# Low-part key subtraction moved from the vector engine to GpSimd, with the GpSimd set-up work for each batch and the start of the expert phase reordered

A Trainium2 kernel in raw Bass, reviewed for correctness before it was run.

## The reference

~~~python
import numpy as np
import jax
import jax.numpy as jnp
def _softmax(x, axis=-1):
    return jax.nn.softmax(x, axis=axis)
def _gelu(x):
    return jax.nn.gelu(x, approximate=True)
def _silu(x):
    return jax.nn.silu(x)
def _sigmoid(x):
    return jax.nn.sigmoid(x)
def _layernorm(x, axis=-1, eps=1e-05):
    m = jnp.mean(x, axis=axis, keepdims=True)
    v = jnp.var(x, axis=axis, keepdims=True)
    return (x - m) / jnp.sqrt(v + eps)
def _scatter_add(tgt, idx, src, axis=0):
    return tgt.at[idx].add(src)
def _segment_sum(src, seg, n):
    return jax.ops.segment_sum(src, seg, n)
kernel_name = 'mk_adaln_d1_jaxref_r8_361d2b'
def setup_inputs(seed: int=0):
    np.random.seed(seed)
    _w = jnp.asarray
    def _L0_attn_setup():
        import jax, jax.numpy as jnp
        import numpy as np
        import math
        B, T, E = (2, 256, 256)
        G, QPG, D = (4, 4, 128)
        def sinusoidal_pe(t, d, dtype):
            pos = jnp.arange(t, dtype=jnp.float32)[:, None]
            i = jnp.arange(0, d, 2, dtype=jnp.float32)
            inv_freq = jnp.exp(-(jnp.log(10000.0) * i / d))
            ang = pos * inv_freq
            pe = jnp.zeros((t, d), dtype=jnp.float32)
            pe = pe.at[:, 0::2].set(jnp.sin(ang)).at[:, 1::2].set(jnp.cos(ang))
            return pe.astype(dtype)
        key = jax.random.key(seed)
        ks = jax.random.split(key, 6)
        s = lambda fan_in: 1.0 / math.sqrt(fan_in)
        return {'x': jax.random.normal(ks[0], (B, T, E), dtype=jnp.float32), 'wq': jax.random.uniform(ks[1], (E, G * QPG * D), jnp.float32, -s(E), s(E)), 'bq': jax.random.uniform(ks[2], (G * QPG * D,), jnp.float32, -s(E), s(E)), 'wkv': jax.random.uniform(ks[3], (E, 2 * G * D), jnp.float32, -s(E), s(E)), 'bkv': jax.random.uniform(ks[4], (2 * G * D,), jnp.float32, -s(E), s(E)), 'wo': jax.random.uniform(ks[5], (G * QPG * D, E), jnp.float32, -s(G * QPG * D), s(G * QPG * D))}
    _L0_attn_in = _L0_attn_setup()
    def _L0_ffn_setup():
        import jax, jax.numpy as jnp
        import numpy as np
        NUM_EXPERTS_PER_TOK = 2
        key = jax.random.key(seed)
        k1, k2, k3, k4 = jax.random.split(key, 4)
        B, S, D, O, E = (4, 256, 256, 256, 8)
        x = jax.random.normal(k1, (B, S, D), dtype=jnp.float32)
        gate_w = jax.random.normal(k2, (E, D), dtype=jnp.float32) * (1.0 / np.sqrt(D))
        expert_w = jax.random.normal(k3, (E, O, D), dtype=jnp.float32) * (1.0 / np.sqrt(D))
        expert_b = jax.random.normal(k4, (E, O), dtype=jnp.float32) * 0.01
        return {'x': x, 'gate_w': gate_w, 'expert_w': expert_w, 'expert_b': expert_b}
    _L0_ffn_in = _L0_ffn_setup()
    _L0_c = _w((lambda *s: np.random.randn(*s).astype(np.float32) * 0.05)(2, 256))
    _L0_wmod = _w((lambda *s: np.random.randn(*s).astype(np.float32) * 0.05)(256, 6 * 256) * 256 ** (-0.5))
    _d = {'L0_attn_x': _L0_attn_in['x'], 'L0_attn_wq': _L0_attn_in['wq'], 'L0_attn_bq': _L0_attn_in['bq'], 'L0_attn_wkv': _L0_attn_in['wkv'], 'L0_attn_bkv': _L0_attn_in['bkv'], 'L0_attn_wo': _L0_attn_in['wo'], 'L0_ffn_gate_w': _L0_ffn_in['gate_w'], 'L0_ffn_expert_w': _L0_ffn_in['expert_w'], 'L0_ffn_expert_b': _L0_ffn_in['expert_b'], 'L0_c': _L0_c, 'L0_wmod': _L0_wmod}
    _x0 = _d['L0_attn_x']
    _d['L0_attn_x'] = jax.random.normal(jax.random.fold_in(jax.random.key(seed), 1), (2, 1024, 256), dtype=_x0.dtype)
    del _x0
    return _d
def reference(L0_attn_x, L0_attn_wq, L0_attn_bq, L0_attn_wkv, L0_attn_bkv, L0_attn_wo, L0_ffn_gate_w, L0_ffn_expert_w, L0_ffn_expert_b, L0_c, L0_wmod):
    def _L0_attn_ref(x, wq, bq, wkv, bkv, wo):
        import jax, jax.numpy as jnp
        import numpy as np
        import math
        B, T, E = (2, 256, 256)
        G, QPG, D = (4, 4, 128)
        def sinusoidal_pe(t, d, dtype):
            pos = jnp.arange(t, dtype=jnp.float32)[:, None]
            i = jnp.arange(0, d, 2, dtype=jnp.float32)
            inv_freq = jnp.exp(-(jnp.log(10000.0) * i / d))
            ang = pos * inv_freq
            pe = jnp.zeros((t, d), dtype=jnp.float32)
            pe = pe.at[:, 0::2].set(jnp.sin(ang)).at[:, 1::2].set(jnp.cos(ang))
            return pe.astype(dtype)
        b, t, e = x.shape
        q = (x @ wq + bq).reshape(b, t, G, QPG, D).transpose(0, 2, 3, 1, 4)
        kv = (x @ wkv + bkv).reshape(b, t, G, 1, 2 * D).transpose(0, 2, 3, 1, 4)
        k, v = (kv[..., :D], kv[..., D:])
        pe = sinusoidal_pe(t, D, x.dtype)
        q = q + pe
        k = k + pe
        scores = jnp.einsum('bgqtd,bgksd->bgqts', q, k) / math.sqrt(D)
        causal = jnp.tril(jnp.ones((t, t), dtype=bool))
        scores = jnp.where(causal, scores, -jnp.inf)
        probs = jax.nn.softmax(scores, axis=-1)
        out = jnp.einsum('bgqts,bgksd->btgqd', probs, v).reshape(b, t, G * QPG * D)
        return out @ wo
    def _L0_ffn_ref(x, gate_w, expert_w, expert_b):
        import jax, jax.numpy as jnp
        import numpy as np
        NUM_EXPERTS_PER_TOK = 2
        B, S, D = x.shape
        xf = x.reshape(B * S, D)
        gate_logits = xf @ gate_w.T
        top_vals, top_idx = jax.lax.top_k(gate_logits, NUM_EXPERTS_PER_TOK)
        w = jax.nn.softmax(top_vals.astype(jnp.float32), axis=-1).astype(x.dtype)
        y_all = jnp.einsum('td,eod->teo', xf, expert_w) + expert_b[None, :, :]
        y_sel = jnp.take_along_axis(y_all, top_idx[:, :, None], axis=1)
        out = jnp.sum(y_sel * w[:, :, None], axis=1)
        return out.reshape(B, S, -1)
    x = L0_attn_x
    mod = (_silu(L0_c) @ L0_wmod).reshape(L0_c.shape[0], 6, 1, -1)
    sa, ca, ga, sb, cb, gb = (mod[:, 0], mod[:, 1], mod[:, 2], mod[:, 3], mod[:, 4], mod[:, 5])
    ga = (2 * (ga >= 0) - 1) * jnp.maximum(jnp.abs(ga), 0.25)
    gb = (2 * (gb >= 0) - 1) * jnp.maximum(jnp.abs(gb), 0.25)
    h = _layernorm(x, axis=-1) * (1 + ca) + sa
    x = x + ga * _L0_attn_ref(h, L0_attn_wq, L0_attn_bq, L0_attn_wkv, L0_attn_bkv, L0_attn_wo)
    h = _layernorm(x, axis=-1) * (1 + cb) + sb
    x = x + gb * _L0_ffn_ref(h, L0_ffn_gate_w, L0_ffn_expert_w, L0_ffn_expert_b)
    return x
_drawn_inputs = setup_inputs
def setup_inputs(seed=0):
    import zlib
    import numpy as np
    out = dict(_drawn_inputs(seed))
    spreads = {}
    factors = {'L0_attn_wq': 6.173,
     'L0_attn_bq': 8.0,
     'L0_attn_wkv': 3.393,
     'L0_attn_bkv': 5.693,
     'L0_attn_wo': 3.031,
     'L0_ffn_expert_b': 38.134}
    for name, (base, spread) in spreads.items():
        noise = np.random.default_rng([zlib.crc32(name.encode()), seed]).standard_normal(out[name].shape)
        drawn = base * np.exp(spread * noise) if base else spread * noise
        out[name] = jnp.asarray(drawn.astype(out[name].dtype))
    for name, factor in factors.items():
        out[name] = (out[name] * factor).astype(out[name].dtype)
    return out
~~~

## The kernel before

This version passed the check below.

Parts that the change does not touch are left out, as marked.

~~~python
from contextlib import ExitStack
import numpy as np
import concourse.bass as bass
from concourse import mybir
F32 = mybir.dt.float32
F32R = mybir.dt.float32r
BF16 = mybir.dt.bfloat16
U32 = mybir.dt.uint32
ALU = mybir.AluOpType
ACT = mybir.ActivationFunctionType
AXIS_X = mybir.AxisListType.X
P = 128
B, T, E = 2, 1024, 256
G, QPG, D = 4, 4, 128
HEADS = G * QPG
KE = E // P
NT = T // P
CH = 512
NC = T // CH
TPC = CH // P
EXPERTS, O = 8, 256
EPS = 1e-5
SCALE = float(1.0 / np.sqrt(np.float32(D)))
MASKED = -3.0e38
FREE = 2
MIX = [0, 2, 1, 3, 4, 5, 6, 7]
BANK_READ = [max(MIX.index(2 * i), MIX.index(2 * i + 1)) + 1 for i in range(EXPERTS // 2)]
SA, CA, GA, SB, CB, GB = range(6)
STEPS = [(c, j) for c in range(NC) for j in range((c + 1) * TPC)]
NS = len(STEPS)
PT = 3
LAG = 2
LAST_STEP = [max(q for q in range(NS) if STEPS[q][0] == c) for c in range(NC)]
SECOND_HIDDEN = [0, 2, 4, 6]
FIRST_KEYS = 3
FIRST_TURN = 2
PIECES = []
# ... lines 38 to 45 left out
FIRST_PIECE = [next(q for q in range(NS) if PIECES[q][0] == i) for i in range(NT)]
# ... lines 47 to 51 left out
PROBS = prob_offset(NT)
# ... lines 53 to 62 left out
def adaln_block(nc, x, wq, bq, wkv, bkv, wo, gate_w, expert_w, expert_b, c_in, wmod, out):
    ctx = ExitStack()
    with ctx:
        def sem(name):
            return ctx.enter_context(nc.semaphore(name))
# ... lines 68 to 81 left out
        kv_at = here()
        k_hi = sb("k_hi", [P, G, T], F32R)
        k_lo = sb("k_lo", [P, G, T], F32R)
        v_hi = sb("v_hi", [P, NT, G, D], F32R)
        v_lo = sb("v_lo", [P, NT, G, D], F32R)
# ... lines 87 to 181 left out
        ps_s = ctx.enter_context(nc.psum_tensor("ps_s", [P, 2, T], F32))
        ps_t = ctx.enter_context(nc.psum_tensor("ps_t", [P, 2, CH], F32))
        ps_o = ctx.enter_context(nc.psum_tensor("ps_o", [P, CH], F32))
        ps_m = ctx.enter_context(nc.psum_tensor("ps_m", [P, CH], F32))
        def kv_bank(u):
            return ps_s[:, (u % 4) // 2, (u % 2) * CH:(u % 2 + 1) * CH]
        def raw_of(u):
            return raw[:, (u if u < G * NC else u + 1) % 2, :]
        x_in = [sem(f"x_in{i}") for i in range(NC + B - 1)]
# ... lines 191 to 200 left out
        wkv_hi_set, wkv_lo_set = sem("wkv_hi_set"), sem("wkv_lo_set")
        kv_mm, kv_raw, kv_hi, k_cut, v_cut = sem("kv_mm"), sem("kv_raw"), sem("kv_hi"), sem("k_cut"), sem("v_cut")
        shift_set = sem("shift_set")
        acc_zero = sem("acc_zero")
# ... lines 205 to 239 left out
        def _(sp):
            sp.dma_start(c_rows[:, :], c_in).then_inc(c_in_set, 16)
            for c in range(NC):
                tiles = slice(c * TPC, (c + 1) * TPC)
                sp.dma_start(xs[:, tiles, :], x_tiles[:, tiles, :]).then_inc(x_in[c], 16)
            sp.dma_start(wkv_raw[:, :, :, :, :].rearrange("p k g two d -> p k (g two d)"), wkv_v).then_inc(wkv_in, 16)
# ... lines 246 to 248 left out
            for b in range(1, B):
                tiles = slice(b * NT, (b + 1) * NT)
                sp.dma_start(xs[:, tiles, :], x_tiles[:, tiles, :]).then_inc(x_in[NC + b - 1], 16)
            def load_head(n, r, g):
# ... lines 253 to 295 left out
        def _(pool):
            pool.memset(ident[:, :], 0.0).then_inc(pool_step, 1)
            pool.memset(ident_bf[:, :], 0.0).then_inc(pool_step, 1)
            pool.memset(mask_bf[:, :], 0.0).then_inc(pool_step, 1)
            pool.wait_ge(pool_step, 3)
            pool.affine_select(out=ident[:, :], in_=ident[:, :], compare_op=ALU.not_equal, fill=1.0, base=0,
                               pattern=[[-1, P]], channel_multiplier=1).then_inc(const_set, 1)
            pool.affine_select(out=ident_bf[:, :], in_=ident_bf[:, :], compare_op=ALU.not_equal, fill=1.0, base=0,
                               pattern=[[-1, P]], channel_multiplier=1).then_inc(const_set, 1)
            pool.affine_select(out=mask_bf[:, :], in_=mask_bf[:, :], compare_op=ALU.is_ge, fill=MASKED, base=0,
                               pattern=[[-1, P]], channel_multiplier=1).then_inc(const_set, 1)
            pool.memset(ones_row[:, :], 1.0).then_inc(const_set, 1)
            pool.memset(neg_half[:, :], -0.5).then_inc(const_set, 1)
            pool.iota(iota8[:, :], pattern=[[1, EXPERTS]], base=0, channel_multiplier=0,
                      allow_small_or_imprecise_dtypes=True).then_inc(const_set, 1)
            for z in (pz_hi, pz_lo):
                pool.memset(z[:, :].bitcast(F32), 0.0).then_inc(const_set, 1)
            pool.wait_ge(const_set, 5)
            def inverse_deviations(lo, hi, count):
                pool.wait_ge(var_set, count)
                pool.tensor_tensor(rstd[:, lo:hi], var_eps[:, lo:hi], neg_half[:, lo:hi],
                                   ALU.pow).then_inc(rstd_set, 1)
            for c in range(NC):
                inverse_deviations(c * TPC, (c + 1) * TPC, c + 1)
            def cut_wkv(b):
                for i, (hi, lo) in enumerate(((wk_hi, wk_lo), (wv_hi, wv_lo))):
                    for k in range(KE):
                        pool.wait_ge(wkv_hi_set, 4 * b + 2 * i + k + 1)
                        pool.tensor_tensor(lo[:, k, :, :], wkv_raw[:, k, :, i, :], hi[:, k, :, :].bitcast(F32),
                                           ALU.subtract).then_inc(wkv_lo_set, 1)
            def clear_sums(b):
                pool.wait_ge(ht_mm[b], NC * KE)
                pool.memset(acc[:, b * NT:(b + 1) * NT, :], 0.0).then_inc(acc_zero, 1)
            def values_lo(b):
                for j in range(NT):
                    pool.wait_ge(kv_hi, 16 * b + G * NC + j + 1)
                    pool.tensor_tensor(v_lo[:, j, :, :].rearrange("p g d -> p (g d)"), raw_of(G * NC + j),
                                       v_hi[:, j, :, :].rearrange("p g d -> p (g d)").bitcast(F32),
                                       ALU.subtract).then_inc(v_cut, 1)
            def second_hidden_lo():
                for u in range(NC * KE):
                    c, k = divmod(u, KE)
                    part = slice(T + c * CH, T + (c + 1) * CH)
                    pool.wait_ge(ht_hi[1], u + 1)
                    pool.tensor_tensor(h_lo[:, k, part], h1_raw[:, u % 2, :], h_hi[:, k, part].bitcast(F32),
                                       ALU.subtract).then_inc(ht_lo[1], 1)
            def cut_wq(n, par):
                pool.wait_ge(wq_in, (n + 1) * 16)
                if not (isinstance(n, int) and n < 2):
                    pool.wait_ge(q_mm, n * NC - 2)
                pool.sem_inc(seen_pool, 1)
                pool.tensor_scalar(wq_hi[par][:, :, :], wq_raw[:, :, :], 1.0, 1.0, ALU.mult, ALU.mult).then_inc(w_step, 1)
                pool.wait_ge(w_step, n * 2 + 1)
                pool.tensor_tensor(wq_lo[par][:, :, :], wq_raw[:, :, :], wq_hi[par][:, :, :].bitcast(F32),
                                   ALU.subtract).then_inc(wq_cut, 1)
            def cut_wo(n, par):
                pool.wait_ge(wo_in, (n + 1) * 16)
                if not (isinstance(n, int) and n < 2):
                    pool.wait_ge(y_mm, n * 4 - 4)
                pool.sem_inc(seen_pool, 1)
                pool.tensor_scalar(wo_hi[par][:, :], wo_raw[:, :], 1.0, 1.0, ALU.mult, ALU.mult).then_inc(w_step, 1)
                pool.wait_ge(w_step, n * 2 + 2)
                pool.tensor_tensor(wo_lo[par][:, :], wo_raw[:, :], wo_hi[par][:, :].bitcast(F32),
                                   ALU.subtract).then_inc(wo_cut, 1)
            for b in range(B):
                cut_wkv(b)
                cut_wq(b * HEADS, 0)
                cut_wo(b * HEADS, 0)
                cut_wq(b * HEADS + 1, 1)
                if b == 0:
                    pool.wait_ge(xn_set, NT)
                    inverse_deviations(0, NT, NC + 1)
                values_lo(b)
                clear_sums(b)
                cut_wo(b * HEADS + 1, 1)
                if b == 0:
                    second_hidden_lo()
                for g in range(2, G):
                    cut_wq(b * HEADS + g, g % 2)
                    cut_wo(b * HEADS + g, g % 2)
                with pool.Fori(1, QPG) as r:
                    for g in range(G):
                        cut_wq(r * G + (b * HEADS + g), g % 2)
                        cut_wo(r * G + (b * HEADS + g), g % 2)
            def row(n):
                return acc[:, bass.ds(n, 1), :].rearrange("p n e -> p (n e)")
            def residual(n, b):
                pool.tensor_tensor(row(n), row(n), gmod[:, b, 0, :], ALU.mult).then_inc(xga_set, 1)
                pool.wait_ge(xga_set, n + 1)
                pool.sem_inc(seen_pool, 1)
                pool.tensor_tensor(row(n), row(n), x_again[:, bass.ds(n, 1), :].rearrange("p n e -> p (n e)"),
                                   ALU.add).then_inc(x1_set, 1)
            def inverse_deviation(n, par):
                pool.wait_ge(ve2_set, n + 1)
                pool.tensor_tensor(rs2[:, par, :], ve2[:, par, :], neg_half[:, 0:1], ALU.pow).then_inc(rs2_set, 1)
            def hidden_lo(n, par):
                pool.wait_ge(h2_hi_set, n + 1)
                pool.tensor_tensor(h2_lo[par][:, :, :], h2[:, par, :, :], h2_hi[par][:, :, :].bitcast(F32),
                                   ALU.subtract).then_inc(h2_lo_set, 1)
            def finish(n, b, par, use):
                pool.wait_ge(out_done[par], use * 16 + 16)
                pool.wait_ge(mixed, (n + 2) * EXPERTS)
                pool.tensor_tensor(y_sum[:, par, :], y_even[:, par, :], y_odd[:, par, :], ALU.add).then_inc(ysum_set, 1)
                pool.wait_ge(ysum_set, n + (FREE + 1))
                pool.tensor_tensor(y_sum[:, par, :], y_sum[:, par, :], gmod[:, b, 1, :], ALU.mult).then_inc(ysc_set, 1)
# ... lines 401 to 438 left out
        def _(pe):
# ... lines 440 to 460 left out
            def turn_normalised(u):
                c, k = divmod(u, KE)
                pe.wait_ge(xn_set, TPC * (c + 1))
                if u >= 2:
# ... lines 465 to 469 left out
            def turn_second(u):
                c, k = divmod(u, KE)
                pe.wait_ge(xn1_set, TPC * (c + 1))
                if u == 1:
# ... lines 474 to 491 left out
            def queries(n, par, b, c):
                pe.wait_ge(wq_cut, n + 1)
                tokens = slice(b * T + c * CH, b * T + (c + 1) * CH)
                for k in range(KE):
                    last = product(ps_m[:, :], (wq_hi[par][:, k, :], wq_lo[par][:, k, :]),
                                   (h_hi[:, k, tokens], h_lo[:, k, tokens]), k == 0, k == KE - 1)
                last.then_inc(q_mm, 1)
            def score_piece(n, par, g, q, first):
# ... lines 500 to 502 left out
                if q == FIRST_PIECE[i] and not (first and i < 2):
                    pe.wait_ge(exp_set, n * NT + (i - 1))
                rows = slice(i * P, (i + 1) * P)
                col = score_offset(i) + c0
                keys = slice(c0, c0 + w)
                last = product(ps_s[:, i % 2, col:col + w], (q_hi[par][:, rows], q_lo[par][:, rows]),
                               (k_hi[:, g, keys], k_lo[:, g, keys]), True, not ends)
                if ends:
                    diag = score_offset(i) + i * P
# ... lines 512 to 539 left out
            def project(n, par, c, pair):
# ... lines 541 to 544 left out
                for i in range(2):
                    rows = slice((2 * pair + i) * P, (2 * pair + i + 1) * P)
                    last = product(ps_m[:, i * E:(i + 1) * E], (o_hi[c][:, rows], o_lo[c][:, rows]),
                                   (wo_hi[par][:, :], wo_lo[par][:, :]), True, True)
                last.then_inc(y_mm, 1)
            def turn_weights(u):
                e2, k = divmod(u, KE)
                if u == 0:
                    pe.wait_ge(we_in, 16)
# ... lines 554 to 585 left out
            def frame(n, l, b):
# ... lines 587 to 591 left out
                for q in range(NS):
# ... lines 593 to 617 left out
                    if first and q in SECOND_HIDDEN:
                        turn_second(SECOND_HIDDEN.index(q))
                    if b == 0 and l + 1 == HEADS and FIRST_KEYS <= q < FIRST_KEYS + G * NC:
                        keys(1, q - FIRST_KEYS)
                    if q == 7:
                        if prev:
# ... lines 624 to 645 left out
            def keys(b, u):
                c, g = divmod(u, G)
                if u == 0:
                    pe.wait_ge(wkv_lo_set, 4 * b + 2)
# ... lines 650 to 653 left out
                if u >= 4:
                    pe.wait_ge(kv_raw, 16 * b + u - 3)
                tokens = slice(b * T + c * CH, b * T + (c + 1) * CH)
                for k in range(KE):
                    last = product(kv_bank(u), (wk_hi[:, k, g, :], wk_lo[:, k, g, :]),
# ... lines 659 to 675 left out
            for b in range(B):
# ... lines 677 to 700 left out
                queries(n0, 0, b, 1)
                pe.wait_ge(k_cut, G * NC * (b + 1))
                for q in range(NS):
                    score_piece(n0, 0, 0, q, b == 0)
# ... lines 705 to 721 left out
            def mix_bias(n, par):
                pe.wait_ge(coef_t_set, n + 1)
                pe.matmul(ps_m[:, 0:O], coef_t[:, par, :], ebias[:, :], start=True, stop=True).then_inc(yb_mm, 1)
            def experts(n, par, e2):
                if e2 == 0:
                    pe.wait_ge(h2_lo_set, n + 1)
                pe.wait_ge(mixed, n * EXPERTS + BANK_READ[e2])
                for k in range(KE):
                    w = [t[:, k, 2 * e2:2 * e2 + 2, :].rearrange("p x o -> p (x o)") for t in (we_hi, we_lo)]
                    last = product(kv_bank(e2), (h2_hi[par][:, k, :], h2_lo[par][:, k, :]), w, k == 0, k == KE - 1)
                last.then_inc(moe_mm, 1)
            def slot(n, par, more):
                experts(n, par, 0)
                turn_coef(n, par)
                if more:
                    turn_hidden(n + 1, 1 - par)
                experts(n, par, 1)
                mix_bias(n, par)
                if more:
                    gate(n + 1, 1 - par)
                experts(n, par, 2)
                experts(n, par, 3)
            pe.sem_inc(moe_mm, FREE * EXPERTS // 2)
            n = B * HEADS - 1
            for q in range(NS - LAG, NS):
                weigh_values(n, G - 1, q, False)
            pe.wait_ge(we_lo_set, EXPERTS // 2 * KE)
            pe.wait_ge(logits_set, 1)
            experts(0, 0, 0)
            pe.wait_ge(y_add, n * 4 + 2)
            project(n, 1, 1, 0)
            experts(0, 0, 1)
            pe.wait_ge(y_add, n * 4 + 3)
            project(n, 1, 1, 1)
            turn_hidden(1, 1)
            pe.wait_ge(y_add, n * 4 + 4)
            turn_coef(0, 0)
            gate(1, 1)
            mix_bias(0, 0)
            experts(0, 0, 2)
            experts(0, 0, 3)
            with pe.Fori(0, B * NT // 4 - 1) as it:
                for i in range(4):
                    slot(it * 4 + (i + 1), (i + 1) % 2, True)
            for n in range(B * NT - 3, B * NT):
                slot(n, n % 2, n + 1 < B * NT)
        @block.scalar
        def _(act):
            def keep_hi(dst, src, scale=1.0):
                return nc.scalar.activation(dst, src, ACT.Copy, scale=scale)
            act.dma_start(wmod_sb[:, :, 0:2 * E].rearrange("p k (m e) -> p k m e", e=E),
                          wmod_v[:, :, SA:CA + 1, :]).then_inc(wmod_in[0], 16)
            act.wait_ge(rows_used, 1)
            nc.scalar.activation(sig_tmp[:, 0, :], silu_c[:, :, :].rearrange("p k b -> p (k b)"), ACT.Exp,
                                 scale=-1.0).then_inc(sig_exp, 1)
            act.dma_start(bias_rows[0:HEADS, :], bq.rearrange("(h d) -> h d", d=D)).then_inc(small_in, 16)
            act.dma_start(bias_rows[HEADS:HEADS + G, :], bkv_v[0, :, :]).then_inc(small_in, 16)
            act.dma_start(vb_row[0:1, :].rearrange("o (g d) -> o g d", d=D), bkv_v[1:2, :, :]).then_inc(small_in, 16)
            act.dma_start(gate_rows[:, :], gate_w).then_inc(small_in, 16)
            def cut_weights(b, i):
                act.wait_ge(wkv_in, 16 * (b + 1))
                for k in range(KE):
                    keep_hi((wk_hi, wv_hi)[i][:, k, :, :], wkv_raw[:, k, :, i, :]).then_inc(wkv_hi_set, 1)
            def hidden(b, u):
                c, k = divmod(u, KE)
                src = ps_t[:, u % 2, :] if b == 0 else (ps_m if u else ps_o)[:, :]
                mid = (raw, h1_raw)[b][:, u % 2, :]
                act.wait_ge(ht_mm[b], u + 1)
                if u >= 2:
                    act.wait_ge(ht_lo[b], u - 1)
                nc.scalar.activation(mid, src, ACT.Identity, scale=modt[:, 1, k, b:b + 1],
# ... lines 793 to 829 left out
            def frame(n, l, b):
# ... lines 831 to 833 left out
                for q in range(NS):
# ... lines 835 to 858 left out
                    if b + 1 < B and l + 1 == HEADS:
                        if q == 0:
                            act.wait_ge(t_mm, n * NS)
                        if q < 2:
                            cut_weights(1, q)
                        if FIRST_KEYS <= q < FIRST_KEYS + G * NC:
                            upper(1, q - FIRST_KEYS)
            def upper(b, u):
                act.wait_ge(kv_raw, 16 * b + u + 1)
                if u < G * NC:
                    c, g = divmod(u, G)
                    dst = k_hi[:, g, c * CH:(c + 1) * CH]
                else:
                    dst = v_hi[:, u - G * NC, :, :].rearrange("p g d -> p (g d)")
                keep_hi(dst, raw_of(u)).then_inc(kv_hi, 1)
            def hidden2(n, b, par, bank=None):
                if bank is None:
# ... lines 876 to 894 left out
            def weights_hi(u):
                e2, k = divmod(u, KE)
                act.wait_ge(we_t, u + 1)
                keep_hi(we_hi[:, k, 2 * e2:2 * e2 + 2, :].rearrange("p x o -> p (x o)"),
# ... lines 899 to 945 left out
        def _(dve):
# ... lines 947 to 964 left out
            def modulation_columns(pair):
                dve.wait_ge(modt_mm, pair + 1)
                for i in range(2):
                    cols = slice(i * KE * B, (i + 1) * KE * B)
                    last = nc.vector.tensor_scalar(modt[:, 2 * pair + i, :, :].rearrange("p k b -> p (k b)"),
                                                   (kv_bank(2), ps_m)[pair][:, cols], float(i), None, ALU.add)
# ... lines 971 to 975 left out
            for c in range(NC):
                dve.wait_ge(rstd_set, c + 1)
                for i in range(c * TPC, (c + 1) * TPC):
                    nc.vector.tensor_scalar(xs[:, i, :], xs[:, i, :], mv[:, i, 0:1], rstd[:, i:i + 1],
                                            ALU.subtract, ALU.mult).then_inc(xn_set, 1)
                if c == 0:
                    modulation_columns(0)
            for u in range(NC * KE):
                c, k = divmod(u, KE)
                part = slice(c * CH, (c + 1) * CH)
                dve.wait_ge(ht_hi[0], u + 1)
                nc.vector.tensor_tensor(h_lo[:, k, part], raw[:, u % 2, :], h_hi[:, k, part].bitcast(F32),
                                        ALU.subtract).then_inc(ht_lo[0], 1)
                if u == KE:
                    dve.wait_ge(x_in[NC], 16)
# ... lines 991 to 997 left out
            dve.wait_ge(vb_mm, 1)
            nc.vector.tensor_copy(v_bias[:, :], ps_o[:, :]).then_inc(vb_set, 1)
            deviations(1, 0, NT)
            def kv_raw_part(b, u):
                if 2 <= u < G * NC:
                    dve.wait_ge(k_cut, G * NC * b + u - 1)
                elif u == G * NC:
                    dve.wait_ge(k_cut, G * NC * (b + 1))
                elif u == G * NC + 1:
                    dve.wait_ge(q_lo_set, b * HEADS * NC + 1)
                elif u == G * NC + 2:
                    dve.wait_ge(q_lo_set, b * HEADS * NC + 2)
                elif u > G * NC + 2:
                    dve.wait_ge(v_cut, NT * b + u - G * NC - 1)
                elif b == 0:
                    dve.wait_ge(ht_lo[0], NC * KE)
                else:
                    dve.wait_ge(q_lo_set, b * HEADS * NC)
                dve.wait_ge(kv_mm, 16 * b + u + 1)
                if u < G * NC:
                    c, g = divmod(u, G)
                    last = nc.vector.scalar_tensor_tensor(raw_of(u), kv_bank(u),
                                                          qk_bias[:, HEADS + g:HEADS + g + 1],
                                                          pos[:, c * CH:(c + 1) * CH], ALU.add, ALU.add)
                else:
                    last = nc.vector.tensor_tensor(raw_of(u), ps_t[:, u % 2, :], v_bias[:, :], ALU.add)
                last.then_inc(kv_raw, 1)
            def second_shift():
                dve.wait_ge(rstd_set, NC + 1)
                nc.vector.scalar_tensor_tensor(var_eps[:, :], mv[:, :, 0], -1.0, rstd[:, :], ALU.mult,
                                               ALU.mult).then_inc(shift_set, 1)
            def keys_lo(b, u):
                c, g = divmod(u, G)
                part = slice(c * CH, (c + 1) * CH)
                dve.wait_ge(kv_hi, 16 * b + u + 1)
                nc.vector.tensor_tensor(k_lo[:, g, part], raw_of(u), k_hi[:, g, part].bitcast(F32),
                                        ALU.subtract).then_inc(k_cut, 1)
            def maxima(n, par, i):
                w = (i + 1) * P
                dve.wait_ge(s_mm, n * NT + (i + 1))
                col = score_offset(i)
                nc.vector.tensor_reduce(neg_max[:, par, i:i + 1], ps_s[:, i % 2, col:col + w], AXIS_X, ALU.max,
                                        negate=True).then_inc(max_set, 1)
            def probs_lo(n, q):
                c, j = STEPS[q]
                dve.wait_ge(pt_hi_set, n * NS + (q + 1))
                lo = (max(j, c * TPC) - c * TPC) * P
                hi_t, lo_t = [(z[:, P:2 * P] if q in LAST_STEP else t[:, q % PT, lo:CH])
                              for z, t in ((pz_hi, pt_hi), (pz_lo, pt_lo))]
                nc.vector.tensor_tensor(lo_t, ps_t[:, q % 2, lo:CH], hi_t.bitcast(F32),
                                        ALU.subtract).then_inc(pt_lo_set, 1)
            def output_lo(n, c):
                dve.wait_ge(o_hi_set, n * NC + (c + 1))
                nc.vector.tensor_tensor(o_lo[c][:, :], ps_o[:, :], o_hi[c][:, :].bitcast(F32),
                                        ALU.subtract).then_inc(o_lo_set, 1)
            def queries_raw(n, g, b, c, r, after=None):
                head = r + g * QPG
                bias = qk_bias[:, head:head + 1] if isinstance(head, int) else qk_bias[:, bass.ds(head, 1)]
                if after:
                    dve.wait_ge(*after)
                else:
                    dve.wait_ge(q_lo_set, n * NC + (c - 1))
                dve.wait_ge(q_mm, n * NC + (c + 1))
                nc.vector.scalar_tensor_tensor(raw[:, c, :], ps_m[:, :], bias, pos[:, c * CH:(c + 1) * CH],
                                               ALU.add, ALU.add).then_inc(q_raw, 1)
            def queries_lo(n, par, c):
                part = slice(c * CH, (c + 1) * CH)
                dve.wait_ge(q_hi_set, n * NC + (c + 1))
                nc.vector.scalar_tensor_tensor(q_lo[par][:, part], raw[:, c, :], SCALE,
                                               q_hi[par][:, part].bitcast(F32), ALU.mult,
                                               ALU.subtract).then_inc(q_lo_set, 1)
            def sum_inverse(n, par, c):
                part = slice(c * TPC, (c + 1) * TPC)
                dve.wait_ge(exp_set, n * NT + (c + 1) * TPC)
                nc.vector.reciprocal(rsum[:, par, part], sums[:, par, part]).then_inc(rsum_set, 1)
            def add_projection(n, par, b, c, pair):
                dve.wait_ge(y_mm, n * 4 + (2 * c + pair + 1))
# ... lines 1075 to 1082 left out
            def frame(n, l, b, r):
                par, g = l % 2, l % G
                prev, nxt, nxt2 = l > 0, l + 1 < HEADS, l + 2 < HEADS
                for q in range(NS):
                    if q == 1 and prev:
                        output_lo(n - 1, 1)
                    if q == 1 and nxt:
                        maxima(n + 1, 1 - par, 1)
                    probs_lo(n, q)
                    if q == LAST_STEP[0] + LAG:
                        output_lo(n, 0)
                    if q == 10 and nxt2:
                        queries_raw(n + 2, (l + 2) % G, b, 0, r(2))
                    if q != 1 and nxt and PIECES[q][3]:
                        maxima(n + 1, 1 - par, PIECES[q][0])
                    if q == 11 and nxt2:
                        queries_lo(n + 2, par, 0)
                    if q == 2:
                        sum_inverse(n, par, 0)
                    if q == 6:
                        sum_inverse(n, par, 1)
                    if q == 0 and nxt:
                        queries_raw(n + 1, (l + 1) % G, b, 1, r(1))
                    if q == 2 and nxt:
                        queries_lo(n + 1, 1 - par, 1)
                    if q == 3 and prev:
                        add_projection(n - 1, 1 - par, b, 1, 0)
                    if q == 6 and prev:
                        add_projection(n - 1, 1 - par, b, 1, 1)
                    if q == 7:
                        add_projection(n, par, b, 0, 0)
                    if q == 8:
                        add_projection(n, par, b, 0, 1)
                    if b + 1 < B and l + 1 == HEADS:
                        if FIRST_KEYS <= q < FIRST_KEYS + G * NC:
                            kv_raw_part(1, q - FIRST_KEYS)
                        if FIRST_KEYS < q < FIRST_KEYS + G * NC + 1:
                            keys_lo(1, q - FIRST_KEYS - 1)
                    if b + 1 == B and l + 2 == HEADS:
                        if q == 1:
                            repeat_silu()
                        if q == 10:
                            modulation_part(0, 0)
                            modulation_part(0, 1)
                        if q == 11:
                            modulation_part(0, 2)
                            modulation_part(0, 3)
                    if b + 1 == B and l + 1 == HEADS:
                        if 1 <= q < 5:
                            modulation_part(1, q - 1)
                        if FIRST_TURN <= q < FIRST_TURN + EXPERTS // 2 * KE:
                            weights_lo(q - FIRST_TURN)
                        if 6 <= q < 8:
                            statistics(q - 6, q - 6)
                        if 8 <= q < 10:
                            normalise(q - 8, q - 8)
                        if q == 10:
                            statistics(2, 0)
            def repeat_silu():
                for k in range(KE):
                    for b in range(B):
                        last = nc.vector.tensor_scalar(silu_b[:, k, b, :], ident[:, :], 0.0, silu_c[:, k, b:b + 1],
                                                       ALU.mult, ALU.add)
                last.then_inc(silu_b_set, 1)
            def weights_lo(u):
                e2, k = divmod(u, KE)
                dve.wait_ge(we_hi_set, u + 1)
                hi, lo = [t[:, k, 2 * e2:2 * e2 + 2, :].rearrange("p x o -> p (x o)") for t in (we_hi, we_lo)]
                nc.vector.tensor_tensor(lo, kv_bank(2 + u % 2), hi.bitcast(F32), ALU.subtract).then_inc(we_lo_set, 1)
            def modulation_part(b, i):
                g = (ps_m[:, :], kv_bank(0))[b]
# ... lines 1154 to 1163 left out
                    nc.vector.tensor_tensor(size, g, size, ALU.max).then_inc(gmod_step, 1)
                else:
                    dve.wait_ge(gmod_step, 3 * b + 3)
                    nc.vector.scalar_tensor_tensor(gmod[:, b, :, :].rearrange("p m e -> p (m e)"), sign, -1.0, size,
                                                   ALU.add, ALU.mult).then_inc(gmod_set, 1)
            def row(n):
                return acc[:, bass.ds(n, 1), :].rearrange("p n e -> p (n e)")
            def statistics(n, par):
                if not (isinstance(n, int) and n < 2):
                    dve.wait_ge(xn2_set, n - 1)
                dve.wait_ge(x1_set, n + 1)
                nc.vector.bn_stats(st2[:, par, :], row(n)).then_inc(ln_step, 1)
                dve.wait_ge(ln_step, n * 2 + (B * NT + 1))
                dve.sem_inc(seen, 1)
                nc.vector.bn_aggr(mv2[:, par, :], st2[:, par, :]).then_inc(ln_step, 1)
                dve.wait_ge(ln_step, n * 2 + (B * NT + 2))
                nc.vector.tensor_scalar(ve2[:, par, :], mv2[:, par, 1:2], EPS, None, ALU.add).then_inc(ve2_set, 1)
            def normalise(n, par):
                if not (isinstance(n, int) and n < 2):
                    dve.wait_ge(h2_t, n - 1)
                dve.wait_ge(rs2_set, n + 1)
                nc.vector.tensor_scalar(xn2[:, par, :], row(n), mv2[:, par, 0:1], rs2[:, par, :],
                                        ALU.subtract, ALU.mult).then_inc(xn2_set, 1)
            for b in range(B):
                n0 = b * HEADS
                nk = G * NC
                if b == 0:
                    dve.wait_ge(pos_in, 16)
                    dve.wait_ge(vb_set, 1)
                    for u in range(nk):
                        kv_raw_part(0, u)
                        if u >= 1:
                            keys_lo(0, u - 1)
                        if u == G * NC // 2:
                            modulation_columns(1)
                            second_shift()
                    keys_lo(0, nk - 1)
                else:
                    output_lo(n0 - 1, 1)
                queries_raw(n0, 0, b, 0, 0, after=(k_cut, nk * (b + 1)))
                kv_raw_part(b, nk)
                if b > 0:
                    add_projection(n0 - 1, 1, b - 1, 1, 0)
                queries_lo(n0, 0, 0)
                if b > 0:
                    add_projection(n0 - 1, 1, b - 1, 1, 1)
                kv_raw_part(b, nk + 1)
                queries_raw(n0, 0, b, 1, 0, after=(v_cut, NT * b + 1))
                queries_lo(n0, 0, 1)
                for i in range(NT):
                    maxima(n0, 0, i)
                    if i + 2 < NT:
                        kv_raw_part(b, nk + i + 2)
                    elif i + 2 == NT:
                        queries_raw(n0 + 1, 1, b, 0, 0, after=(v_cut, NT * (b + 1)))
                queries_lo(n0 + 1, 1, 0)
                dve.wait_ge(acc_zero, b + 1)
                frame(n0, 0, b, lambda d: d // G)
                with dve.Fori(0, (HEADS - 4) // G) as it:
                    for s in range(G):
                        frame(it * G + (n0 + 1 + s), 1 + s, b, lambda d, s=s, it=it: it + (1 + s + d) // G)
                for l in range(HEADS - 3, HEADS):
                    frame(n0 + l, l, b, lambda d, l=l: (l + d) // G)
            def choose(n, par):
                dve.wait_ge(logits_set, n + 1)
                dve.sem_inc(seen, 1)
                nc.vector.max(top_v[:, par, :], logits[:, par, :]).then_inc(gate_step, 1)
                dve.wait_ge(gate_step, n * 7 + 1)
                nc.vector.tensor_scalar(gap[:, par, :], top_v[:, par, 1:2], top_v[:, par, 0:1], None,
                                        ALU.subtract).then_inc(gap_set, 1)
                nc.vector.max_index(top_i[:, par, :], top_v[:, par, :], logits[:, par, :]).then_inc(gate_step, 1)
                dve.wait_ge(gate_step, n * 7 + 2)
# ... lines 1236 to 1292 left out
_INS = ['L0_attn_x', 'L0_attn_wq', 'L0_attn_bq', 'L0_attn_wkv', 'L0_attn_bkv', 'L0_attn_wo', 'L0_ffn_gate_w',
        'L0_ffn_expert_w', 'L0_ffn_expert_b', 'L0_c', 'L0_wmod']
_OUTS = [((B, T, E), 'float32')]
def kernel(**inputs):
# ... lines 1297 to 1302 left out
    for name in _INS:
        a = _np.ascontiguousarray(inputs[name])
        arrays[f"in_{name}_dram"] = a
        args.append(nc.dram_tensor(f"in_{name}_dram", a.shape, _mybir.dt.from_np(a.dtype), kind="ExternalInput").ap())
    for i, (shape, dtype) in enumerate(_OUTS):
        dt = _mybir.dt.from_np(_np.dtype(dtype))
        args.append(nc.dram_tensor(f"out_{i}_dram", shape, dt, kind="ExternalOutput").ap())
# ... lines 1310 to 1313 left out
~~~

## The change

The vector engine is busy while keys and values are projected, so the subtraction that produces `k_lo` moves to GpSimd, which already does the same for `v_lo`. GpSimd's work at the start of each batch is reordered so that key cuts come soon after the first query-weight cut. The first output-weight cut, which is needed later, follows the value cuts. On the tensor engine, the third expert pair of the first tile is issued earlier to fill a wait.

~~~diff
--- before.py
+++ after.py
@@ -325,8 +325,15 @@
                                            ALU.subtract).then_inc(wkv_lo_set, 1)
             def clear_sums(b):
                 pool.wait_ge(ht_mm[b], NC * KE)
                 pool.memset(acc[:, b * NT:(b + 1) * NT, :], 0.0).then_inc(acc_zero, 1)
+            def keys_lo(b):
+                for u in range(G * NC):
+                    c, g = divmod(u, G)
+                    part = slice(c * CH, (c + 1) * CH)
+                    pool.wait_ge(kv_hi, 16 * b + u + 1)
+                    pool.tensor_tensor(k_lo[:, g, part], raw_of(u), k_hi[:, g, part].bitcast(F32),
+                                       ALU.subtract).then_inc(k_cut, 1)
             def values_lo(b):
                 for j in range(NT):
                     pool.wait_ge(kv_hi, 16 * b + G * NC + j + 1)
                     pool.tensor_tensor(v_lo[:, j, :, :].rearrange("p g d -> p (g d)"), raw_of(G * NC + j),
@@ -359,14 +366,15 @@
                                    ALU.subtract).then_inc(wo_cut, 1)
             for b in range(B):
                 cut_wkv(b)
                 cut_wq(b * HEADS, 0)
-                cut_wo(b * HEADS, 0)
-                cut_wq(b * HEADS + 1, 1)
                 if b == 0:
                     pool.wait_ge(xn_set, NT)
                     inverse_deviations(0, NT, NC + 1)
+                keys_lo(b)
+                cut_wq(b * HEADS + 1, 1)
                 values_lo(b)
+                cut_wo(b * HEADS, 0)
                 clear_sums(b)
                 cut_wo(b * HEADS + 1, 1)
                 if b == 0:
                     second_hidden_lo()
@@ -753,13 +761,13 @@
             experts(0, 0, 1)
             pe.wait_ge(y_add, n * 4 + 3)
             project(n, 1, 1, 1)
             turn_hidden(1, 1)
+            experts(0, 0, 2)
             pe.wait_ge(y_add, n * 4 + 4)
             turn_coef(0, 0)
             gate(1, 1)
             mix_bias(0, 0)
-            experts(0, 0, 2)
             experts(0, 0, 3)
             with pe.Fori(0, B * NT // 4 - 1) as it:
                 for i in range(4):
                     slot(it * 4 + (i + 1), (i + 1) % 2, True)
@@ -1025,14 +1033,8 @@
             def second_shift():
                 dve.wait_ge(rstd_set, NC + 1)
                 nc.vector.scalar_tensor_tensor(var_eps[:, :], mv[:, :, 0], -1.0, rstd[:, :], ALU.mult,
                                                ALU.mult).then_inc(shift_set, 1)
-            def keys_lo(b, u):
-                c, g = divmod(u, G)
-                part = slice(c * CH, (c + 1) * CH)
-                dve.wait_ge(kv_hi, 16 * b + u + 1)
-                nc.vector.tensor_tensor(k_lo[:, g, part], raw_of(u), k_hi[:, g, part].bitcast(F32),
-                                        ALU.subtract).then_inc(k_cut, 1)
             def maxima(n, par, i):
                 w = (i + 1) * P
                 dve.wait_ge(s_mm, n * NT + (i + 1))
                 col = score_offset(i)
@@ -1115,10 +1117,8 @@
                         add_projection(n, par, b, 0, 1)
                     if b + 1 < B and l + 1 == HEADS:
                         if FIRST_KEYS <= q < FIRST_KEYS + G * NC:
                             kv_raw_part(1, q - FIRST_KEYS)
-                        if FIRST_KEYS < q < FIRST_KEYS + G * NC + 1:
-                            keys_lo(1, q - FIRST_KEYS - 1)
                     if b + 1 == B and l + 2 == HEADS:
                         if q == 1:
                             repeat_silu()
                         if q == 10:
@@ -1191,14 +1191,11 @@
                     dve.wait_ge(pos_in, 16)
                     dve.wait_ge(vb_set, 1)
                     for u in range(nk):
                         kv_raw_part(0, u)
-                        if u >= 1:
-                            keys_lo(0, u - 1)
                         if u == G * NC // 2:
                             modulation_columns(1)
                             second_shift()
-                    keys_lo(0, nk - 1)
                 else:
                     output_lo(n0 - 1, 1)
                 queries_raw(n0, 0, b, 0, 0, after=(k_cut, nk * (b + 1)))
                 kv_raw_part(b, nk)
~~~

## The check

The check is the build for the chip, then a run in the instruction-level simulator with its race detector on. The run must end, and the outputs must be finite and agree with the reference within bounds. The ways it can end:

A. it passes
B. a data race: two accesses to the same memory (SBUF, PSUM or DRAM) that nothing orders, a PSUM bank conflict among them
C. a semaphore race: a wait that different increments can meet, or an increment or clear that is not ordered with a wait and can change what the wait sees
D. deadlock or hang: instructions wait on each other for ever, whether the build finds the cycle, the simulator stops, or the run times out
E. NaN or inf turns up in an output or on the way
F. wrong values: finite, but they differ from the reference by more than the check allows
G. a read of memory that was never written or still holds another tile's data, or an access out of bounds
H. the build refuses the kernel: no space, an operand or instruction that the hardware rules do not allow, or a check of the builder such as low-precision accumulation
I. the chip stops the program with an error

## The review, before the run

**`w_step` on GpSimd (least trusted).** `cut_wq` and `cut_wo` share this semaphore. Each adds one with its `tensor_scalar`, then waits for that result before subtracting. The targets are absolute: `pool.wait_ge(w_step, n * 2 + 1)` in `cut_wq` and `pool.wait_ge(w_step, n * 2 + 2)` in `cut_wo`. They therefore fix the order wq(0), wo(0), wq(1), wo(1), and so on.

- Old order: wq(0) raises it to 1 and waits for 1. wo(0) raises it to 2 and waits for 2. wq(1) raises it to 3 and waits for 3.
- New order for b = 0: `cut_wq(b * HEADS, 0)` raises it to 1 and waits for 1. `inverse_deviations` and `keys_lo(0)` do not touch it. `cut_wq(b * HEADS + 1, 1)` raises it to 2 and then waits for 1 * 2 + 1 = 3.

The third increment belongs to `cut_wo(b * HEADS, 0)`, which now stands after `values_lo(b)` in the same in-order GpSimd stream. GpSimd cannot reach it.

An increment from hidden code is very unlikely. In the old order these two helpers supply exactly 2n+1 and 2n+2, and 32 increments precede batch 1, whose first target is 33. A spare increment would have let the old waits pass before their own `tensor_scalar` finished, and the old version passed. The change edits neither helper. Batch 1 repeats the fault: wq(17) would see 34 and wait for 35.

**What stalls behind it.** `values_lo(0)` never runs, so `v_cut` stays 0. The vector engine stops at `queries_raw(n0, 0, b, 1, 0, after=(v_cut, NT * b + 1))`. `wq_cut` stays at 1, and `acc_zero` is never raised. No other engine raises `w_step`, so the run cannot end.

**Is anything faulty earlier?**
- `raw` buffers: the vector engine rewrites a slot for 2 <= u < 8 only after `dve.wait_ge(k_cut, G * NC * b + u - 1)`. GpSimd raises `k_cut` on completion of the subtraction that read the slot. For u = 2 it waits for 1, the cut of u = 0. Safe.
- Entry 8 uses `raw[1]`, last held by key 7, and waits for `k_cut` 8. `queries_raw` with c = 0 overwrites `raw[0]` after the same count. Safe.
- `k_hi` read: `pool.wait_ge(kv_hi, 16 * b + u + 1)` follows ScalarE's `upper`, which itself waits for `kv_raw`, so both inputs are ready.
- `k_lo` read by TensorE: `pe.wait_ge(k_cut, G * NC * (b + 1))`. There are eight increments per batch, all from one engine. Counts hold.
- `second_shift` waits for `rstd_set` NC + 1 at u = 4. `inverse_deviations(0, NT, NC + 1)` was moved ahead of `keys_lo(0)`, so no cycle arises there.
- `deviations(1, 0, NT)` comes before the key loop on the vector engine, so the `var_set` wait is met too.
- GpSimd operands of `keys_lo` are all in SBUF: `raw`, `k_hi`, `k_lo`. The dtypes and the `bitcast(F32)` match the removed vector code. No PSUM access and no build rule is broken.
- The b = 1 key loop in the last frame loses only the vector `keys_lo`. GpSimd would supply `k_cut` after `cut_wq(16, 0)`, whose `q_mm` target of 30 covers heads 0 to 14.

**Expert reorder.** `experts(0, 0, 2)` still waits for its own `mixed` count, and `we_lo_set` 8 precedes it. The order of `moe_mm` increments among the expert pairs is unchanged. This code is not reached.

**Numerics and uninitialised reads.** The subtraction is the same fp32 operation with the same operands. The early part reads nothing that was not written.

The `w_step` shortfall does not depend on timing: two increments can be reached, and three are required.

Chances: A 2%, B 1%, C 1%, D 94%, E 0.5%, F 0.5%, G 0.5%, H 0.4%, I 0.1%.

Forecast: D

## The result

The version deadlocked.

~~~text
DeadlockException: Deadlock detected!
simulate(): machine quiescent with 61 timeline(s) still parked — deadlock:
  core 0 I-1304: parked on DeviceAcquire { device: Engine { engine: PE, component: WAIT_STAGE }, role: OTHER, parts: DeviceParts { mask: 65535, mode: 0 } }
  core 0 I-1304: parked on SemWait { wait: SyncWait { sync_type: semaphore, id: 138, ant_name: Some("kv_raw"), wait_mode: sem_ge_imm, wait_value: Some(11), wait_reg: None }, receive_overhead_ns: 29 }
  core 0 I-1305: parked on DeviceAcquire { device: Engine { engine: PE, component: WAIT_STAGE }, role: OTHER, parts: DeviceParts { mask: 65535, mode: 0 } }
  core 0 I-1306: parked on DeviceAcquire { device: Engine { engine: PE, component: WAIT_STAGE }, role: OTHER, parts: DeviceParts { mask: 65535, mode: 0 } }
  core 0 I-1307: parked on DeviceAcquire { device: Engine { engine: PE, component: WAIT_STAGE }, role: OTHER, parts: DeviceParts { mask: 65535, mode: 0 } }
  core 0 I-1308: parked on DeviceAcquire { device: Engine { engine: PE, component: WAIT_STAGE }, role: OTHER, parts: DeviceParts { mask: 65535, mode: 0 } }
  core 0 I-1309: parked on DeviceAcquire { device: Engine { engine: PE, component: WAIT_STAGE }, role: OTHER, parts: DeviceParts { mask: 65535, mode: 0 } }
  core 0 I-1311: parked on DeviceAcquire { device: Engine { engine: PE, component: WAIT_STAGE }, role: OTHER, parts: DeviceParts { mask: 65535, mode: 0 } }
  core 0 I-1312: parked on DeviceAcquire { device: Engine { engine: PE, component: WAIT_STAGE }, role: OTHER, parts: DeviceParts { mask: 65535, mode: 0 } }
  core 0 I-1324: parked on DeviceAc
~~~

## The repair

A later version passed the same check. Against the failing version:

~~~diff
--- before.py
+++ after.py
@@ -365,21 +365,21 @@
                 pool.tensor_tensor(wo_lo[par][:, :], wo_raw[:, :], wo_hi[par][:, :].bitcast(F32),
                                    ALU.subtract).then_inc(wo_cut, 1)
             for b in range(B):
                 cut_wkv(b)
                 cut_wq(b * HEADS, 0)
                 if b == 0:
                     pool.wait_ge(xn_set, NT)
                     inverse_deviations(0, NT, NC + 1)
                 keys_lo(b)
+                cut_wo(b * HEADS, 0)
                 cut_wq(b * HEADS + 1, 1)
                 values_lo(b)
-                cut_wo(b * HEADS, 0)
                 clear_sums(b)
                 cut_wo(b * HEADS + 1, 1)
                 if b == 0:
                     second_hidden_lo()
                 for g in range(2, G):
                     cut_wq(b * HEADS + g, g % 2)
                     cut_wo(b * HEADS + g, g % 2)
                 with pool.Fori(1, QPG) as r:
                     for g in range(G):
~~~

## Why

**The fault.** `cut_wq` and `cut_wo` share the semaphore `w_step` and wait for absolute counts. For head n, `cut_wq` raises it by one and then runs `pool.wait_ge(w_step, n * 2 + 1)`. `cut_wo` raises it by one and then runs `pool.wait_ge(w_step, n * 2 + 2)`. These targets hold only if GpSimd calls the helpers in the order wq(0), wo(0), wq(1), wo(1), and so on.

The changed order in GpSimd's stream for b = 0 is:

1. `cut_wq(b * HEADS, 0)`: `w_step` becomes 1, and the wait for 1 passes.
2. `inverse_deviations`, then `keys_lo(b)`: neither touches `w_step`.
3. `cut_wq(b * HEADS + 1, 1)`: `w_step` becomes 2, and the wait is for 3.
4. `values_lo(b)`.
5. `cut_wo(b * HEADS, 0)`: holds the third increment.

The waiter is item 3 and the increment it needs is item 5, later in the same in-order stream. GpSimd therefore waits on itself.

**How the tool's message follows.** `values_lo(0)` never runs, so `v_cut` stays at 0. On the vector engine, eight key entries and then `kv_raw_part(b, nk)` and `kv_raw_part(b, nk + 1)` bring `kv_raw` to 10. Next in that stream stands `queries_raw(n0, 0, b, 1, 0, after=(v_cut, NT * b + 1))`, which waits for `v_cut` 1. The eleventh `kv_raw` increment comes after it, in the loop over `maxima`.

The tensor engine is parked on `kv_raw` with `wait_value: Some(11)`, one more than the vector engine can deliver. The other PE instructions listed are parked on the wait stage. PE is downstream in the chain, not its cause.

**The repair.** It moves `cut_wo(b * HEADS, 0)` from after `values_lo(b)` to just before `cut_wq(b * HEADS + 1, 1)`. The steps on `w_step` become 1, 2, 3 against targets 1, 2, 3. That is a cure: the increment now precedes its waiter. The same call order serves b = 1, where the failing version would have had 34 against a target of 35 (not run).

The rest of the change stays in the version that passed: `keys_lo` on GpSimd, the earlier `inverse_deviations`, and the earlier `experts(0, 0, 2)`. None of these caused the deadlock.

**What is not settled.** The printed text ends before any GpSimd entry, so no line shows `w_step` parked. In `cut_wq`, `pool.wait_ge(wq_in, (n + 1) * 16)` comes first, and the SP lines that issue those loads are left out. If SP's load order also ties wq(1) to the cut of wo(0), GpSimd could stop at that earlier wait. The misplaced `cut_wo` would still be the cause, and the repair would let both waits be met. Which PE call holds the wait for 11 is also in lines left out.

## On a chip

Yes, by the code: the third increment stands behind the wait that needs it in one engine's stream, so no timing can deliver it. The Trainium skill page "Debugging Trainium Hangs" names unsatisfiable semaphore waits as a cause of kernel hangs, which end at the runtime's execution timeout. No run on a chip is shown.

## The review in hindsight

The review was right, in both cause and letter. The deciding step was to write out the count on the shared semaphore for the new call order: "`cut_wq(b * HEADS + 1, 1)` raises it to 2 and then waits for 1 * 2 + 1 = 3." It then found the missing increment later in the same stream. Its next step, that the vector engine stops at the `v_cut` wait, fits the tool's line: by the code `kv_raw` can reach at most 10, and PE waits for 11.

There is one small gap. It took for granted that wq(1) gets as far as its `tensor_scalar`. The wait on `wq_in` stands before that, and the loads that satisfy it are in SP lines left out. That leaves the exact parking point open, but not the letter.

## What to carry to other kernels

When calls are reordered within one engine's stream, list every semaphore the moved helpers raise or wait on, and recount it in the new order. A semaphore shared by two helpers with absolute targets such as `n * 2 + 1` and `n * 2 + 2` fixes their call order, even where their data are independent. The wait a simulator prints first may be a downstream one: count how far its semaphore can get, then follow the blocked producer back engine by engine.
